# A change to a kernel

A Trainium2 kernel in raw Bass. Each change is traced through the code before it is run; then its result is given, and at the end why.

## The inputs

From the reference program:

~~~python
kernel_name = 'mk_conv_preact_d2_conv_nchw96_d9cb63'
~~~

The reference program's inputs, by name, type and shape:

~~~text
x: float32 [4, 96, 48, 48]
L0_conv_w1: float32 [192, 96]
L0_conv_b1: float32 [192]
L0_conv_w2: float32 [96, 192]
L0_conv_b2: float32 [96]
L0_conv_ln_w: float32 [96]
L0_conv_ln_b: float32 [96]
L1_conv_in_proj_w: float32 [384, 96]
L1_conv_conv_w: float32 [192, 1, 3, 3]
L1_conv_conv_b: float32 [192]
L1_conv_x_proj_w: float32 [4, 38, 192]
L1_conv_dt_proj_w: float32 [4, 192, 6]
L1_conv_dt_proj_b: float32 [4, 192]
L1_conv_A_log: float32 [4, 192, 16]
L1_conv_Ds: float32 [4, 192]
L1_conv_ln_g: float32 [192]
L1_conv_ln_b: float32 [192]
L1_conv_c1_w: float32 [384, 192, 1, 1]
L1_conv_c1_b: float32 [384]
L1_conv_bn1_g: float32 [384]
L1_conv_bn1_b: float32 [384]
L1_conv_bn1_m: float32 [384]
L1_conv_bn1_v: float32 [384]
L1_conv_c2_w: float32 [384, 1, 3, 3]
L1_conv_c2_b: float32 [384]
L1_conv_bn2_g: float32 [384]
L1_conv_bn2_b: float32 [384]
L1_conv_bn2_m: float32 [384]
L1_conv_bn2_v: float32 [384]
L1_conv_c3_w: float32 [96, 384, 1, 1]
L1_conv_c3_b: float32 [96]
L1_conv_se1_w: float32 [48, 96]
L1_conv_se1_b: float32 [48]
L1_conv_se2_w: float32 [96, 48]
L1_conv_se2_b: float32 [96]
~~~

## The kernel

This version passes the check below. Parts that the changes do not touch are left out, as marked.

~~~python
from contextlib import ExitStack
import concourse.bass as bass
from concourse import mybir
BATCH, C, H, W = 4, 96, 48, 48
L = H * W
E = 192
NSTATE = 16
RANK = 6
HALF_WIN = 6
ROWS = 8
CH = ROWS * W
NCH = L // CH
TQ_Y, TQ_X = 8, 16
KEY_Y, KEY_X = TQ_Y + 2 * HALF_WIN, TQ_X + 2 * HALF_WIN
KEYS = KEY_Y * KEY_X
KC = 4 * KEY_X
NKC = KEYS // KC
NT_Y, NT_X = H // TQ_Y, W // TQ_X
TILES = NT_Y * NT_X
PADW = W + 2
PADN = PADW * PADW
QS = 6
PC = L // 3
PC_CUTS = [(0, 512), (512, PC - 512)]
RUNS = 3 * QS
PIECES = RUNS * NSTATE
PASS = 3 * NSTATE
RING = 8
BLOCK = 4
Y_BANK, B_BANK, C_BANK = 0, 2, (4, 6)
DT_BANK = 6
DT_AT = (6, 10, 14)
CUBIC_AT, LOG1P_AT, CUMSUM_AT = 28, 32, 34
LN_1E12 = 27.631021115928547
CUB_SCALE = 3 ** -0.5
LOG_MARGIN = 6e-8
NEG = -1e30
XR = 2 * RANK
def key_origin(i, j):
    return (min(max(TQ_Y * i - HALF_WIN, 0), H - KEY_Y), min(max(TQ_X * j - HALF_WIN, 0), W - KEY_X))
def kind(i, n):
    return 0 if i == 0 else (2 if i == n - 1 else 1)
PACK = [("ident", 128), ("gmean", C), ("mean96", C), ("sum96", C), ("mean192", 128),
# ... lines 44 to 49 left out
BACK = [("c1a", 2 * E), ("c1bm", 2 * E), ("c3", 3 * C), ("se1", E // 4), ("se2", E // 2)]
def columns(table):
    at, out = 0, {}
    for name, width in table:
        out[name] = (at, width)
        at += width
    return out, at
PCOL, PWIDTH = columns(PACK)
BCOL, BWIDTH = columns(BACK)
XPM = 96 + XR
XPW = 3 * 4 * XPM
class Signal:
    def __init__(self, ctx, nc, name, per=1):
        self.sem = ctx.enter_context(nc.semaphore(name))
        self.per = per
    def at(self, b, k=None):
        return b * self.per + (self.per if k is None else k)
def build(nc, x, pack, back, xpw, masks, maskq, sels, out):
    f32, bf16 = mybir.dt.float32, mybir.dt.bfloat16
    ALU, ACT, AX = mybir.AluOpType, mybir.ActivationFunctionType, mybir.AxisListType
    with ExitStack() as ctx:
        def sb(name, shape, dt=f32):
            return ctx.enter_context(nc.sbuf_tensor(name, shape, dt))
        def sig(name, per=1):
            return Signal(ctx, nc, name, per)
        PK = sb("packed_weights", [128, PWIDTH])
        SEL = sb("state_selectors", [96, 3 * NSTATE * 128], bf16)
        MQ = sb("window_query_rows", [24, 128], bf16)
        X1 = sb("x_after_layer0", [C, L])
        XS = [sb(f"scan_input_{g}", [128, L]) for g in range(3)]
        PBC = sb("b_c_split_rows", [96, 4, L], bf16)
        RD = sb("dt_rows", [32 + XR, L])
        U = sb("work", [128, 5 * L + 2 * RING * PC + L])
        TW = sb("softplus_w", [128, L])
        TL = sb("softplus_l", [128, L])
        SM = sb("small", [128, 128])
        CARRY = sb("scan_state", [128, NSTATE])
        NA = sb("neg_a", [128, QS * NSTATE])
        PS = ctx.enter_context(nc.psum_tensor("psum", [128, 8, 512], f32))
        def w(name, rows=128, lo=0, n=None):
            at, width = PCOL[name]
            return PK[0:rows, at + lo:at + lo + (width - lo if n is None else n)]
        def wb(name, rows=128, lo=0, n=None):
            at, width = BCOL[name]
            return TW[0:rows, at + lo:at + lo + (width - lo if n is None else n)]
        def u(at, width=L, rows=128):
            return U[0:rows, at:at + width]
        def two_banks(bank):
            return PS[:, bank:bank + 2, :].rearrange("p a n -> p (a n)")[:, 0:PC]
        def piece_at(r):
            q, i = divmod(r, 3)
            return (2 - i if q % 2 else i) * PC
        def chunked(ap):
            return ap.rearrange("p (a b) -> p a b", b=CH)
        def image(ap):
            return ap.rearrange("p (h w) -> p h w", w=W)
        def half(h):
            return slice(h * L // 2, (h + 1) * L // 2)
        def ps3(rows, h, lo=0):
            return PS[lo:lo + rows, 3 * h:3 * h + 3, 0:CH]
        def image_t(ap):
            return ap.rearrange("p (w h) -> p h w", h=H)
        def ps6(rows, lo=0):
            return PS[lo:lo + rows, 0:NCH, 0:CH]
        def ps_rows(rows, lo=0):
            return ps6(rows, lo).rearrange("p a (r w) -> p a r w", w=W)
        def interior(pad):
            v = pad.rearrange("p (h w) -> p h w", w=PADW)[:, 1:1 + H, 1:1 + W]
            return v.rearrange("p (a r) w -> p a r w", r=ROWS)
        def one(name, rows=C, at=0):
            return w(name, rows, at, 1)
        def small(k, rows=C, n=1):
            return SM[0:rows, k:k + n]
        BN_STATS = 0
        MV, VC, DM, MG, STD, RSTD = 36, 38, 39, 40, 42, 44
# ... lines 125 to 127 left out
        CT = 104
        EPS5, ONE, CUBB, CUBC, LEAST = 120, 121, 122, 123, 124
        XG, XN, XL, SQ, NR, DD = (k * L for k in range(6))
        HID = [3 * L, 4 * L]
        at = 6 * L
        tile_at = {}
        for name, width in [("query", 128), ("keys", KEYS), ("rest", KEYS), ("exp", KEYS), ("wts", KEYS),
                            ("keysT", NKC * C), ("wtsT", NKC * 128), ("diag", 128)]:
            tile_at[name] = (at, width)
            at += 2 * width
        assert at <= 11 * L
        def tb(name, t, rows=128):
            a, width = tile_at[name]
            return u(a + (t % 2) * width, width, rows)
        MK = PBC[0:24, 0:3, :].rearrange("p a n -> p (a n)")[:, 0:9 * KEYS]
        X0 = XS[0][0:C, :]
        FG = 0
        PAD = [L, L + PADN]
        FDIAG = L + 2 * PADN
        ACC = FDIAG + 9 * 128
        R1 = 0
        T2 = ACC + L
        mid = u(T2, L // 2, 96).bitcast(bf16)
        G = [k * PC for k in range(RING)]
        A = [(RING + k) * PC for k in range(RING)]
        top = 2 * RING * PC
        DL = [top, top + L]
        CS = [top + 2 * L, top + 3 * L]
        UX = top + 4 * L
        YS = top + 5 * L
        XP = YS
        assert T2 + L // 2 <= top
        YA, YB, SA, SBQ, SD = (k * L for k in range(5))
        PAD2 = [5 * L + k * PADN for k in range(3)]
        ZG = PAD2[2] + PADN
        BDIAG = ZG + L
        assert BDIAG + 9 * 128 <= 6 * L + 2 * RING * PC
        MIX = [4 * L, 3 * L, 2 * L]
        T3, OUT = 0, L
        loaded = sig("weights_loaded")
        ready = sig("constants_ready")
        x_free = sig("x_plane_free")
        x_in, mask_in, xpw_in, back_in, stored = (sig(n) for n in
                                                  ("x_in", "masks_in", "xpw_in", "back_weights_in", "stored"))
        gn_stat, gn_mv, gn_mean, gn_mg, gn_dev, gn_vc, gn_var, gn_std, gn_rstd, xg_ready = (
            sig(n, p) for n, p in (("gn_stats", 2 * NCH), ("gn_channel", 2), ("gn_mean", 2), ("gn_mean_sb", 2),
                                   ("gn_dev", 2), ("gn_second", 2), ("gn_var", 2), ("gn_std", 2),
                                   ("gn_rstd", 2), ("gn_out", 2)))
        sq_ready, ssq_ready, nrm_ln, nrm_inv, xn_ready = (sig(n) for n in (
            "squares", "norm2_psum", "norm_ln", "norm_inv", "unit_vectors"))
        mu_ready, dev_ready, dsq_ready, lvar_ready, lvar_ln, linv, lnorm = (sig(n) for n in (
            "ln0_mean", "ln0_dev", "ln0_dev2", "ln0_var", "ln0_var_ln", "ln0_inv", "ln0_scaled"))
        q_ready, k_ready, s_ready, kt_psum, kt_sb, m8_ready, rest_ready, nm_ready, z_ready, exp_ready, exp2_ready, \
            wts_ready, rz_ready, diag_ready, wt_psum, wt_sb, agg_psum, enh_ready = (
                sig(n, TILES) for n in ("queries_copied", "keys_copied", "sims_psum", "keysT_psum", "keysT_sb",
                                        "top8", "rest_of_sims", "neg_max", "exp_sum", "exp_all", "exp_rest",
                                        "weights", "sum_inv", "diag_ready", "weightsT_psum", "weightsT_sb",
                                        "agg_psum", "enhanced"))
        hid_psum, hid_ready, ffn_psum, x1_part, x1_ready = (sig(n, p) for n, p in (
            ("hidden_psum", 4), ("hidden", 4), ("ffn_psum", 2), ("x1_partial", 1), ("x1", 1)))
        pad_zero, fdiag, xi_psum, xi_pad, conv_psum, xs_ready = (sig(n, p) for n, p in (
            ("pads_zero", 1), ("conv_diag", 1), ("xi_psum", 4), ("xi_padded", 4), ("conv_psum", 1),
            ("scan_inputs", 4)))
        xp_psum, hi_ready, r1_ready, mid_ready, mid_placed, lo_ready, rd_ready = (sig(n, p) for n, p in (
            ("x_proj_psum", 8), ("split_hi", 8), ("split_rest", 8), ("split_mid", 8), ("split_mid_placed", 8),
            ("split_lo", 8), ("dt_rows_ready", 4)))
        dt_psum, dt_sb, sp_abs, sp_exp, sp_square, sp_ln, sp_quad, sp_cubic, sp_log1p, dlt_ready, cs_ready, \
            ux_ready = (sig(n, p) for n, p in (
                ("dt_psum", QS * 3), ("dt_raw", QS * 3), ("softplus_abs", QS), ("softplus_exp", QS),
                ("softplus_square", QS), ("softplus_ln", QS), ("softplus_quadratic", QS), ("softplus_cubic", QS),
                ("softplus_log1p", QS), ("dlt", QS), ("dlt_cumsum", QS), ("dlt_x", QS)))
        a_ready, g_ready, gu_ready, b_full, b_used, scanned, carried, c_full, ch_ready, y_added = (
            sig(n, PIECES) for n in ("decay", "guard", "guard_dlt_x", "b_in_psum", "b_used", "scanned",
                                     "state_saved", "c_in_psum", "c_h", "y_added"))
        y_out = sig("y_run_out", RUNS)
        ys_psum, ys_sb, ymu_psum, yd_ready, ysq_ready, yvar_psum, yvar_ln, yinv, yunit = (
            sig(n, p) for n, p in (("ys_psum", 2), ("ys", 2), ("y_mean", 1), ("y_dev", 2), ("y_dev2", 2),
                                   ("y_var", 1), ("y_var_ln", 1), ("y_inv", 1), ("y_unit", 2)))
        zg_ready, z_psum, u_ready, pad2_zero, bdiag, c1_psum, c1_pad, c2_psum, mix_ready, c3_psum, t3_ready = (
            sig(n, p) for n, p in (("z_input", 1), ("z_psum", 2), ("gated", 2), ("pads2_zero", 1),
                                   ("conv2_diag", 1), ("c1_psum", 6), ("c1_padded", 6), ("c2_psum", 2),
                                   ("c2_out", 4), ("c3_psum", 2), ("c3_out", 1)))
        ftap, btap = sig("conv_taps", 8), sig("conv2_taps", 16)
        fconv, bconv = sig("conv_sum", 1), sig("conv2_sum", 2)
        tmean, se1_psum, se1_ready, se2_psum, se2_ready, se_plus, out_ready = (sig(n) for n in (
            "t_mean", "se1_psum", "se1_out", "se2_psum", "se2_out", "se_factor", "out_ready"))
        settled = {e.engine: sig(f"settled_{k}") for k, e in
                   enumerate((nc.sync, nc.gpsimd, nc.scalar, nc.vector))}
        setup_v, setup_a = sig("setup_vector"), sig("setup_scalar")
        LOADS = 3 * 16
        CONSTS = 2
        def alone(eng, *waits):
            for signal, count in waits:
                eng.wait_ge(signal.sem, count)
            eng.sem_inc(settled[eng.engine].sem, 1)
        block = ctx.enter_context(nc.Block())
        @block.sync
        def _(sp):
            sp.dma_start(PK[:, :], pack).then_inc(loaded.sem, 16)
            sp.dma_start(SEL[:, :], sels).then_inc(loaded.sem, 16)
            sp.dma_start(MQ[:, :], maskq).then_inc(loaded.sem, 16)
            with sp.Fori(0, BATCH) as b:
                alone(sp, (x_free, x_free.at(b)))
                sp.dma_start(X0, x[bass.ds(b * C, C), :]).then_inc(x_in.sem, 16)
                sp.dma_start(MK, masks).then_inc(mask_in.sem, 16)
                sp.wait_ge(x1_ready.sem, x1_ready.at(b))
                sp.dma_start(u(XP, XPW), xpw).then_inc(xpw_in.sem, 16)
                sp.wait_ge(y_out.sem, y_out.at(b))
                sp.dma_start(TW[:, 0:BWIDTH], back).then_inc(back_in.sem, 16)
                sp.wait_ge(ys_psum.sem, ys_psum.at(b))
                sp.sem_inc(x_free.sem, 1)
            sp.wait_ge(stored.sem, 16 * (BATCH + 1))
        @block.gpsimd
        def _(pool):
            pool.sem_inc(x_free.sem, 1)
            pool.sem_inc(stored.sem, 16)
            pool.sem_inc(carried.sem, RING)
            pool.sem_inc(y_added.sem, RING)
            pool.sem_inc(ready.sem, 1)
            with pool.Fori(0, BATCH) as b:
                xn_img, xg_img = image(u(XN, L, C)), image(u(XG, L, C))
                def copies(t):
                    i, j = divmod(t, NT_X)
                    ky, kx = key_origin(i, j)
                    alone(pool, *([(kt_psum, kt_psum.at(b, t - 1))] if t >= 2 else []))
                    nc.gpsimd.tensor_copy(tb("query", t, C).rearrange("p (h w) -> p h w", w=TQ_X),
                                          xn_img[:, TQ_Y * i:TQ_Y * (i + 1), TQ_X * j:TQ_X * (j + 1)])\
                        .then_inc(q_ready.sem, 1)
                    nc.gpsimd.tensor_copy(tb("keys", t, C).rearrange("p (h w) -> p h w", w=KEY_X),
                                          xg_img[:, ky:ky + KEY_Y, kx:kx + KEY_X]).then_inc(k_ready.sem, 1)
                pool.wait_ge(xn_ready.sem, xn_ready.at(b))
                copies(0)
                for t in range(TILES):
                    if t + 1 < TILES:
                        copies(t + 1)
                    pool.wait_ge(exp2_ready.sem, exp2_ready.at(b, t + 1))
                    nc.gpsimd.tensor_tensor(tb("wts", t), tb("exp", t), tb("wts", t), ALU.subtract)\
                        .then_inc(wts_ready.sem, 1)
                alone(pool, (x1_ready, x1_ready.at(b)))
                nc.gpsimd.memset(u(PAD[0], 2 * PADN), 0.0).then_inc(pad_zero.sem, 1)
                def cubic(q):
                    pool.wait_ge(sp_quad.sem, sp_quad.at(b, q + 1))
                    nc.gpsimd.tensor_tensor(TW[:, :], TW[:, :], u(CS[q % 2]), ALU.mult).then_inc(sp_cubic.sem, 1)
                def save_state(r, n):
                    q, i = divmod(r, 3)
                    t = b * PIECES + r * NSTATE + n
                    k = n % RING
                    alone(pool, (scanned, t + 1))
                    last = G[k] + (0 if q % 2 else PC - 1)
                    nc.gpsimd.tensor_copy(CARRY[:, n:n + 1], U[:, last:last + 1]).then_inc(carried.sem, 1)
                cubic(0)
                pending = []
                for r in range(RUNS):
                    q, i = divmod(r, 3)
                    if i == 0:
                        pool.wait_ge(dlt_ready.sem, dlt_ready.at(b, q + 1))
                        if q >= 1:
                            pool.wait_ge(gu_ready.sem, gu_ready.at(b, r * NSTATE))
                        nc.gpsimd.tensor_tensor(u(UX), u(DL[q % 2]), XS[q // 2][:, :], ALU.mult)\
                            .then_inc(ux_ready.sem, 1)
                        pool.wait_ge(ux_ready.sem, ux_ready.at(b, q + 1))
                    at = piece_at(r)
                    for n in range(NSTATE):
                        t = b * PIECES + r * NSTATE + n
                        if q + 1 < QS and i * NSTATE + n == CUBIC_AT:
                            cubic(q + 1)
                        pool.wait_ge(g_ready.sem, t + 1)
                        gk = u(G[n % RING], PC)
                        nc.gpsimd.tensor_tensor(gk, gk, u(UX + at, PC), ALU.mult).then_inc(gu_ready.sem, 1)
                        pending.append((r, n))
                        if len(pending) > 3:
                            save_state(*pending.pop(0))
                for r, n in pending:
                    save_state(r, n)
                alone(pool, (ys_psum, ys_psum.at(b, 1)))
                nc.gpsimd.memset(u(PAD2[0], 3 * PADN), 0.0).then_inc(pad2_zero.sem, 1)
        @block.scalar
        def _(act):
            f = nc.scalar.activation
            act.wait_ge(loaded.sem, LOADS)
            act.wait_ge(setup_v.sem, 1)
            f(small(CT, 128, 3), w("bn1v"), ACT.Sqrt, bias=small(EPS5, 128)).then_inc(setup_a.sem, 1)
            f(small(CT + 3, 128, 3), w("bn2v"), ACT.Sqrt, bias=small(EPS5, 128)).then_inc(setup_a.sem, 1)
            f(NA[:, :], w("alog"), ACT.Copy, scale=-1.0).then_inc(setup_a.sem, 1)
            act.wait_ge(ready.sem, CONSTS)
            act.wait_ge(setup_a.sem, 3)
            with act.Fori(0, BATCH) as b:
                def group_norm(l):
                    act.wait_ge(gn_var.sem, gn_var.at(b, l + 1))
                    f(small(STD), PS[0:C, 7, 1:2], ACT.Sqrt, bias=small(EPS5)).then_inc(gn_std.sem, 1)
                def inverse_root(dst, src, bias, ln, done):
                    f(chunked(dst), src, ACT.Ln, bias=bias).then_inc(ln.sem, 1)
                    act.wait_ge(ln.sem, ln.at(b))
                    f(dst, dst, ACT.Exp, scale=-0.5).then_inc(done.sem, 1)
                group_norm(0)
                act.wait_ge(xg_ready.sem, xg_ready.at(b, 1))
                f(u(SQ, L, C), u(XG, L, C), ACT.Square).then_inc(sq_ready.sem, 1)
                act.wait_ge(ssq_ready.sem, ssq_ready.at(b))
                inverse_root(u(NR, L, C), ps6(C), small(LEAST), nrm_ln, nrm_inv)
                act.wait_ge(dev_ready.sem, dev_ready.at(b))
                f(u(SQ, L, C), u(DD, L, C), ACT.Square).then_inc(dsq_ready.sem, 1)
                act.wait_ge(lvar_ready.sem, lvar_ready.at(b))
                act.wait_ge(xn_ready.sem, xn_ready.at(b))
                inverse_root(u(NR, L, C), ps6(C), small(EPS5), lvar_ln, linv)
                for t in range(TILES):
                    p = t % 2
                    m8, nm = small(T_M8 + 8 * p, 128, 8), small(T_NM + p, 128)
                    act.wait_ge(m8_ready.sem, m8_ready.at(b, t + 1))
                    f(nm, m8[:, 0:1], ACT.Copy, scale=-1.0).then_inc(nm_ready.sem, 1)
                    act.wait_ge(nm_ready.sem, nm_ready.at(b, t + 1))
                    if t >= 2:
                        act.wait_ge(rz_ready.sem, rz_ready.at(b, t - 1))
                    f(small(T_E8 + 8 * p, 128, 8), m8, ACT.Exp, bias=nm,
                      accum_out=small(T_Z + p, 128)).then_inc(z_ready.sem, 1)
                    act.wait_ge(rest_ready.sem, rest_ready.at(b, t + 1))
                    if t >= 2:
                        act.wait_ge(wts_ready.sem, wts_ready.at(b, t - 1))
                    f(tb("exp", t).rearrange("p (a n) -> p a n", a=2), PS[:, 2 * p:2 * p + 2, 0:KEYS // 2],
                      ACT.Exp, bias=nm).then_inc(exp_ready.sem, 1)
                    if t >= 2:
                        act.wait_ge(wt_psum.sem, wt_psum.at(b, t - 1))
                    f(tb("wts", t), tb("rest", t), ACT.Exp, bias=nm).then_inc(exp2_ready.sem, 1)
                    act.wait_ge(kt_psum.sem, kt_psum.at(b, t + 1))
                    if t >= 2:
                        act.wait_ge(agg_psum.sem, agg_psum.at(b, t - 1))
                    f(tb("keysT", t, KC), PS[0:KC, 6, 0:NKC * C], ACT.Copy).then_inc(kt_sb.sem, 1)
                for k in range(2):
                    for h in range(2):
                        act.wait_ge(hid_psum.sem, hid_psum.at(b, 2 * k + h + 1))
                        f(chunked(u(HID[k] + h * L // 2, L // 2, C)), ps3(C, h), ACT.Relu, bias=one("b1", C, k))\
                            .then_inc(hid_ready.sem, 1)
                group_norm(1)
                act.wait_ge(pad_zero.sem, pad_zero.at(b))
                for k in range(2):
                    for h in range(2):
                        act.wait_ge(xi_psum.sem, xi_psum.at(b, 2 * k + h + 1))
                        f(interior(u(PAD[k], PADN))[:, 3 * h:3 * h + 3], ps_rows(128)[:, 3 * h:3 * h + 3],
                          ACT.Copy).then_inc(xi_pad.sem, 1)
                act.wait_ge(fconv.sem, fconv.at(b))
                f(XS[2][0:64, :], u(ACC, L, 64), ACT.Silu, bias=one("convb", 64, 1)).then_inc(xs_ready.sem, 1)
                f(image_t(XS[2][64:128, :]), image(U[64:128, ACC:ACC + L]), ACT.Silu,
                  bias=PK[64:128, PCOL["convb"][0] + 1:PCOL["convb"][0] + 2]).then_inc(xs_ready.sem, 1)
                act.wait_ge(conv_psum.sem, conv_psum.at(b))
                f(chunked(XS[0][:, :]), ps6(128), ACT.Silu, bias=one("convb", 128, 0)).then_inc(xs_ready.sem, 1)
                f(XS[1][:, :].rearrange("p (w a r) -> p a r w", a=NCH, r=ROWS), ps_rows(128), ACT.Silu,
                  bias=one("convb", 128, 0)).then_inc(xs_ready.sem, 1)
                def raw_dt(q, j, bank):
                    act.wait_ge(dt_psum.sem, dt_psum.at(b, q * 3 + j + 1))
                    f(u(DL[q % 2] + j * PC, PC), two_banks(bank), ACT.Identity,
                      bias=one("dtb", 128, q)).then_inc(dt_sb.sem, 1)
                def softplus_abs(q):
                    p = q % 2
                    act.wait_ge(dt_sb.sem, dt_sb.at(b, (q + 1) * 3))
                    if q >= 2:
                        act.wait_ge(cs_ready.sem, cs_ready.at(b, q - 1))
                    f(u(CS[p]), u(DL[p]), ACT.Abs).then_inc(sp_abs.sem, 1)
                def softplus_exp(q):
                    act.wait_ge(sp_abs.sem, sp_abs.at(b, q + 1))
                    f(u(CS[q % 2]), u(CS[q % 2]), ACT.Exp, scale=-1.0).then_inc(sp_exp.sem, 1)
                def softplus_square(q):
                    act.wait_ge(sp_exp.sem, sp_exp.at(b, q + 1))
                    if q >= 1:
                        act.wait_ge(dlt_ready.sem, dlt_ready.at(b, q))
                    f(TW[:, :], u(CS[q % 2]), ACT.Square, bias=small(CUBB, 128), scale=CUB_SCALE)\
                        .then_inc(sp_square.sem, 1)
                    act.wait_ge(sp_square.sem, sp_square.at(b, q + 1))
                    f(TW[:, :], TW[:, :], ACT.Identity, bias=small(CUBC, 128)).then_inc(sp_quad.sem, 1)
                def softplus_ln(q):
                    act.wait_ge(sp_exp.sem, sp_exp.at(b, q + 1))
                    f(TL[:, :], u(CS[q % 2]), ACT.Ln, bias=small(ONE, 128)).then_inc(sp_ln.sem, 1)
# ... lines 398 to 423 left out
                for r in range(RUNS):
# ... lines 425 to 429 left out
                    def decay(n):
                        t = b * PIECES + r * NSTATE + n
                        act.wait_ge(y_added.sem, t + 1)
                        f(u(A[n % RING], PC), u(DL[q % 2] + at, PC), ACT.Exp,
                          scale=NA[:, q * NSTATE + n:q * NSTATE + n + 1]).then_inc(a_ready.sem, 1)
                    def guard(n):
                        t = b * PIECES + r * NSTATE + n
                        act.wait_ge(carried.sem, t + 1)
                        if r * NSTATE + n >= RING:
                            act.wait_ge(ch_ready.sem, ch_ready.at(b, r * NSTATE + n + 1 - RING))
                        f(u(G[n % RING], PC), u(CS[q % 2] + at, PC), ACT.Sigmoid,
                          scale=NA[:, q * NSTATE + n:q * NSTATE + n + 1], bias=small(LNC, 128))\
                            .then_inc(g_ready.sem, 1)
# ... lines 443 to 458 left out
                act.wait_ge(y_out.sem, y_out.at(b))
                act.wait_ge(carried.sem, carried.at(b) + RING)
                act.wait_ge(ys_psum.sem, ys_psum.at(b, 1))
                f(chunked(u(YA)), ps6(128), ACT.Identity, bias=small(DSUM, 128)).then_inc(ys_sb.sem, 1)
                act.wait_ge(ys_psum.sem, ys_psum.at(b, 2))
                f(chunked(u(YB, L, 64)), ps6(64), ACT.Identity, bias=small(DSUM + 1, 64)).then_inc(ys_sb.sem, 1)
                act.wait_ge(yd_ready.sem, yd_ready.at(b, 1))
                f(u(SA), u(YA), ACT.Square).then_inc(ysq_ready.sem, 1)
                act.wait_ge(yd_ready.sem, yd_ready.at(b, 2))
                f(u(SBQ, L, 64), u(YB, L, 64), ACT.Square).then_inc(ysq_ready.sem, 1)
                act.wait_ge(yvar_psum.sem, yvar_psum.at(b))
                inverse_root(u(SD), ps6(128), small(EPS5, 128), yvar_ln, yinv)
                act.wait_ge(pad2_zero.sem, pad2_zero.at(b))
                for k in range(3):
                    for h in range(2):
                        act.wait_ge(c1_psum.sem, c1_psum.at(b, 2 * k + h + 1))
                        f(interior(u(PAD2[k], PADN))[:, 3 * h:3 * h + 3], ps_rows(128)[:, 3 * h:3 * h + 3],
                          ACT.Relu, bias=small(B1C + k, 128), scale=small(S1 + k, 128)).then_inc(c1_pad.sem, 1)
# ... lines 477 to 493 left out
                f(small(SE2), PS[0:C, 7, 3:4], ACT.Sigmoid, bias=one("se2b")).then_inc(se2_ready.sem, 1)
                alone(act, (out_ready, out_ready.at(b)))
                act.dma_start(out[bass.ds(b * C, C), :], u(OUT, L, C)).then_inc(stored.sem, 16)
        @block.tensor
        def _(pe):
# ... lines 499 to 501 left out
            pe.wait_ge(ready.sem, CONSTS)
            def plane(lhs_rhs, rows, done, lo=0, halves=None):
                for c in range(NCH):
                    if halves is not None and c % 3 == 0:
                        if c == 3:
                            last.then_inc(done.sem, 1)
                        if halves:
                            signal, count = halves[c // 3]
                            pe.wait_ge(signal.sem, count)
                    for k, (lhs, rhs) in enumerate(lhs_rhs):
                        last = mm(PS[lo:lo + rows, c, 0:CH], lhs, rhs(c), start=(k == 0),
                                  stop=(k == len(lhs_rhs) - 1))
                last.then_inc(done.sem, 1)
            def cut(ap):
                return lambda c: ap[:, c * CH:(c + 1) * CH]
            def turned(ap):
                v = ap.rearrange("p (w h) -> p h w", h=H)
                return lambda c: v[:, c * ROWS:(c + 1) * ROWS, :]
            def taps(pad, diag):
                v = pad.rearrange("p (h w) -> p h w", w=PADW)
                return [(diag[:, k * 128:(k + 1) * 128],
                         lambda c, k=k: v[:, c * ROWS + k // 3:c * ROWS + k // 3 + ROWS, k % 3:k % 3 + W])
                        for k in range(9)]
            with pe.Fori(0, BATCH) as b:
                def group_norm(l):
                    pe.wait_ge(gn_mv.sem, gn_mv.at(b, l + 1))
                    mm(PS[0:C, 7, 0:1], w("gmean", C), small(MV), start=True, stop=True).then_inc(gn_mean.sem, 1)
                    pe.wait_ge(gn_vc.sem, gn_vc.at(b, l + 1))
                    mm(PS[0:C, 7, 1:2], w("gmean", C), small(VC), start=True, stop=True).then_inc(gn_var.sem, 1)
                group_norm(0)
                pe.wait_ge(sq_ready.sem, sq_ready.at(b))
                plane([(w("sum96", C), cut(u(SQ, L, C)))], C, ssq_ready)
                pe.wait_ge(nrm_ln.sem, nrm_ln.at(b))
                plane([(w("mean96", C), cut(u(XG, L, C)))], C, mu_ready)
                pe.wait_ge(dsq_ready.sem, dsq_ready.at(b))
                plane([(w("mean96", C), cut(u(SQ, L, C)))], C, lvar_ready)
                xn_img = image(u(XN, L, C))
                pe.wait_ge(mask_in.sem, b * 16 + 16)
# ... lines 540 to 585 left out
                for k in range(2):
                    plane([(w("w1", C, k * C, C), cut(u(XL, L, C)))], C, hid_psum,
                          halves=[(hid_ready, hid_ready.at(b, h + 1)) for h in range(2)] if k else ())
                plane([(w("w2", C, k * C, C), cut(u(HID[k], L, C))) for k in range(2)], C, ffn_psum,
                      halves=[(hid_ready, hid_ready.at(b, h + 3)) for h in range(2)])
                group_norm(1)
                pe.wait_ge(xg_ready.sem, xg_ready.at(b, 2))
                plane([(w("in_a", C), cut(u(FG, L, C)))], 128, xi_psum, halves=())
                plane([(w("in_b", C), cut(u(FG, L, C)))], 128, xi_psum,
                      halves=[(xi_pad, xi_pad.at(b, h + 1)) for h in range(2)])
                pe.wait_ge(xi_pad.sem, xi_pad.at(b))
                pe.wait_ge(fdiag.sem, fdiag.at(b))
                plane(taps(u(PAD[0], PADN), u(FDIAG, 9 * 128)), 128, conv_psum)
                pe.wait_ge(xs_ready.sem, xs_ready.at(b, 4))
                pe.wait_ge(xpw_in.sem, b * 16 + 16)
                def dt_product(q, j, bank):
                    g, s = divmod(q, 2)
                    for c0, cw in PC_CUTS:
                        last = mm(PS[:, bank + c0 // 512, 0:cw],
                                  PK[32 * s:32 * s + XR, PCOL["dtw"][0] + g * 128:PCOL["dtw"][0] + (g + 1) * 128],
                                  RD[32 * s:32 * s + XR, j * PC + c0:j * PC + c0 + cw], start=True, stop=True)
                    last.then_inc(dt_psum.sem, 1)
                for j in range(8):
                    k, h = divmod(j, 2)
                    m = XPM if k % 2 == 0 else 96
                    if j >= 2:
                        pe.wait_ge(r1_ready.sem, r1_ready.at(b, j - 1))
                        if k % 2 == 1:
                            pe.wait_ge(rd_ready.sem, rd_ready.at(b, j - 1 if k == 1 else j - 3))
                    for c in range(3 * h, 3 * h + 3):
                        for g in range(3):
                            last = mm(PS[0:m, c, 0:CH], u(XP + (g * 4 + k) * XPM, m),
                                      XS[g][:, c * CH:(c + 1) * CH], start=(g == 0), stop=(g == 2))
                    last.then_inc(xp_psum.sem, 1)
                    if 2 <= j < 5:
                        if j == 2:
                            pe.wait_ge(rd_ready.sem, rd_ready.at(b, 2))
                        else:
                            pe.wait_ge(dt_sb.sem, dt_sb.at(b, j - 2))
                        dt_product(0, j - 2, DT_BANK)
                def broadcast(r, n, which, bank, done):
                    g, s = divmod(r // 3, 2)
                    at = piece_at(r)
                    for c0, cw in PC_CUTS:
                        last = mm(PS[:, bank + c0 // 512, 0:cw],
                                  SEL[:, (g * NSTATE + n) * 128:(g * NSTATE + n + 1) * 128],
                                  PBC[:, 2 * s + which, at + c0:at + c0 + cw], start=True, stop=True)
                    last.then_inc(done.sem, 1)
                pe.wait_ge(lo_ready.sem, lo_ready.at(b))
                pe.wait_ge(mid_placed.sem, mid_placed.at(b))
                pe.wait_ge(dt_sb.sem, dt_sb.at(b, 3))
                broadcast(0, 0, 0, B_BANK, b_full)
                broadcast(0, 0, 1, C_BANK[0], c_full)
                def add_y(t):
                    r, n = divmod(t, NSTATE)
                    pe.wait_ge(ch_ready.sem, ch_ready.at(b, t + 1))
                    if n == 0 and r >= 1:
                        pe.wait_ge(y_out.sem, y_out.at(b, r))
                    for c0, cw in PC_CUTS:
                        last = mm(PS[:, Y_BANK + c0 // 512, 0:cw], ident,
                                  u(A[n % RING] + c0, cw), start=(n == 0), stop=(n == NSTATE - 1),
                                  skip_group_check=True)
                    last.then_inc(y_added.sem, 1)
                late_c = None
                for t in range(PIECES - 1):
                    r, n = divmod(t, NSTATE)
                    q, i = divmod(r, 3)
                    r1, n1 = divmod(t + 1, NSTATE)
                    pe.wait_ge(b_used.sem, b_used.at(b, t + 1))
                    broadcast(r1, n1, 0, B_BANK, b_full)
                    if late_c:
                        piece, count = late_c
                        pe.wait_ge(dt_sb.sem, dt_sb.at(b, count))
                        broadcast(*divmod(piece, NSTATE), 1, C_BANK[piece % 2], c_full)
                        late_c = None
                    if t >= 1:
                        add_y(t - 1)
                    if q + 1 < QS and t % PASS in DT_AT:
                        j = DT_AT.index(t % PASS)
                        dt_product(q + 1, j, C_BANK[(n + 1) % 2])
                        late_c = (t + 1, (q + 1) * 3 + j + 1)
                    else:
                        broadcast(r1, n1, 1, C_BANK[(t + 1) % 2], c_full)
                add_y(PIECES - 2)
                add_y(PIECES - 1)
                pe.wait_ge(y_out.sem, y_out.at(b))
                plane([(ident, cut(XS[0][:, :])), (ident, turned(XS[1][:, :]))], 128, ys_psum)
                pe.wait_ge(ys_sb.sem, ys_sb.at(b, 1))
                plane([(ident[:, 0:64], cut(XS[2][:, :])), (ident[:, 64:128], turned(XS[2][:, :]))], 64, ys_psum)
                pe.wait_ge(ys_sb.sem, ys_sb.at(b, 2))
                plane([(w("mean192"), cut(u(YA))), (w("mean192", 64), cut(u(YB, L, 64)))], 128, ymu_psum)
                pe.wait_ge(yd_ready.sem, yd_ready.at(b))
                pe.wait_ge(ysq_ready.sem, ysq_ready.at(b))
                plane([(w("mean192"), cut(u(SA))), (w("mean192", 64), cut(u(SBQ, L, 64)))], 128, yvar_psum)
                pe.wait_ge(yvar_ln.sem, yvar_ln.at(b))
                pe.wait_ge(zg_ready.sem, zg_ready.at(b))
                plane([(w("z_a", C), cut(u(ZG, L, C)))], 128, z_psum)
                pe.wait_ge(u_ready.sem, u_ready.at(b, 1))
                plane([(w("z_b", C), cut(u(ZG, L, C)))], 64, z_psum)
                pe.wait_ge(u_ready.sem, u_ready.at(b, 2))
                pe.wait_ge(back_in.sem, b * 16 + 16)
                for k in range(3):
                    plane([(wb("c1a", 128, k * 128, 128), cut(u(YA))),
                           (wb("c1bm", 64, k * 128, 128), cut(u(YB, L, 64)))], 128, c1_psum,
                          halves=[(c1_pad, c1_pad.at(b, 2 * k + h - 1)) for h in range(2)] if k else ())
                pe.wait_ge(c1_pad.sem, c1_pad.at(b))
                pe.wait_ge(bdiag.sem, bdiag.at(b))
                plane(taps(u(PAD2[2], PADN), u(BDIAG, 9 * 128)), 128, c2_psum, halves=())
                plane([(wb("c3", 128, k * C, C), cut(u(MIX[k]))) for k in range(3)], C, c3_psum,
                      halves=[(mix_ready, mix_ready.at(b, h + 3)) for h in range(2)])
                pe.wait_ge(tmean.sem, tmean.at(b))
                mm(PS[0:E // 4, 7, 2:3], wb("se1", C), small(TMEAN), start=True, stop=True)\
                    .then_inc(se1_psum.sem, 1)
                pe.wait_ge(se1_ready.sem, se1_ready.at(b))
                mm(PS[0:C, 7, 3:4], wb("se2", E // 4), small(SE1, E // 4), start=True, stop=True)\
                    .then_inc(se2_psum.sem, 1)
        @block.vector
        def _(dve):
            v = nc.vector
            v.memset(small(EPS5, 128), 1e-5)
            v.memset(small(ONE, 128), 1.0)
            v.memset(small(CUBB, 128), -0.75 * CUB_SCALE)
            v.memset(small(CUBC, 128), 13 / 16)
            v.memset(small(LEAST, 128), 1e-36)
            v.memset(small(LNC, 128), LN_1E12).then_inc(setup_v.sem, 1)
            dve.wait_ge(loaded.sem, LOADS)
            dve.wait_ge(setup_a.sem, 3)
            steps = 1
            for k, (cb, g, bb, m, sc, off) in enumerate((("c1b", "bn1g", "bn1b", "bn1m", S1, B1C),
                                                         ("c2b", "bn2g", "bn2b", "bn2m", S2, B2C))):
                inv, dif = small(CT + 6, 128, 3), small(CT + 9, 128, 3)
                v.reciprocal(inv, small(CT + 3 * k, 128, 3)).then_inc(setup_v.sem, 1)
                v.tensor_tensor(dif, w(cb), w(m), ALU.subtract).then_inc(setup_v.sem, 1)
                steps += 2
                dve.wait_ge(setup_v.sem, steps)
                v.tensor_tensor(small(sc, 128, 3), w(g), inv, ALU.mult).then_inc(setup_v.sem, 1)
                steps += 1
                dve.wait_ge(setup_v.sem, steps)
                v.tensor_tensor(dif, dif, small(sc, 128, 3), ALU.mult).then_inc(setup_v.sem, 1)
                steps += 1
                dve.wait_ge(setup_v.sem, steps)
                v.tensor_tensor(small(off, 128, 3), dif, w(bb), ALU.add).then_inc(setup_v.sem, 1)
                steps += 1
                dve.wait_ge(setup_v.sem, steps)
            v.tensor_reduce(small(DSUM, 128, 2), w("ds").rearrange("p (a k) -> p a k", k=4), AX.X, ALU.add)\
                .then_inc(ready.sem, 1)
            dve.wait_ge(ready.sem, CONSTS)
            with dve.Fori(0, BATCH) as b:
                def group_norm(l, src, dst):
                    stats = small(BN_STATS, C, 6 * NCH).rearrange("p (a k) -> p a k", k=6)
                    for c in range(NCH):
                        v.bn_stats(stats[:, c, :], src[:, c * CH:(c + 1) * CH]).then_inc(gn_stat.sem, 1)
                    alone(dve, (gn_stat, gn_stat.at(b, (l + 1) * NCH)))
                    v.bn_aggr(small(MV, C, 2), stats).then_inc(gn_mv.sem, 1)
                    dve.wait_ge(gn_mean.sem, gn_mean.at(b, l + 1))
                    v.tensor_copy(small(MG + l), PS[0:C, 7, 0:1]).then_inc(gn_mg.sem, 1)
                    dve.wait_ge(gn_mg.sem, gn_mg.at(b, l + 1))
                    v.tensor_tensor(small(DM), small(MV), small(MG + l), ALU.subtract).then_inc(gn_dev.sem, 1)
                    dve.wait_ge(gn_dev.sem, gn_dev.at(b, l + 1))
                    v.scalar_tensor_tensor(out=small(VC), in0=small(DM), scalar=small(DM), in1=small(MV + 1),
                                           op0=ALU.mult, op1=ALU.add).then_inc(gn_vc.sem, 1)
                    dve.wait_ge(gn_std.sem, gn_std.at(b, l + 1))
                    v.reciprocal(small(RSTD + l), small(STD)).then_inc(gn_rstd.sem, 1)
                    dve.wait_ge(gn_rstd.sem, gn_rstd.at(b, l + 1))
                    v.tensor_scalar(dst, src, small(MG + l), small(RSTD + l), ALU.subtract, ALU.mult)\
                        .then_inc(xg_ready.sem, 1)
                dve.wait_ge(x_in.sem, b * 16 + 16)
                group_norm(0, X0, u(XG, L, C))
                dve.wait_ge(mu_ready.sem, mu_ready.at(b))
                dve.wait_ge(xg_ready.sem, xg_ready.at(b, 1))
                v.tensor_tensor(chunked(u(DD, L, C)), chunked(u(XG, L, C)), ps6(C), ALU.subtract)\
                    .then_inc(dev_ready.sem, 1)
                dve.wait_ge(nrm_inv.sem, nrm_inv.at(b))
                dve.wait_ge(stored.sem, b * 16 + 16)
                v.scalar_tensor_tensor(out=u(XN, L, C), in0=u(NR, L, C), scalar=1e12, in1=u(XG, L, C),
                                       op0=ALU.min, op1=ALU.mult).then_inc(xn_ready.sem, 1)
                dve.wait_ge(linv.sem, linv.at(b))
                v.scalar_tensor_tensor(out=u(XL, L, C), in0=u(DD, L, C), scalar=one("ln0w"), in1=u(NR, L, C),
                                       op0=ALU.mult, op1=ALU.mult).then_inc(lnorm.sem, 1)
                dve.wait_ge(lnorm.sem, lnorm.at(b))
                xl_img = image(u(XL, L, C))
                for t in range(TILES + 1):
                    if t < TILES:
                        p = t % 2
                        sims = PS[:, 2 * p:2 * p + 2, 0:KEYS // 2]
                        m8 = small(T_M8 + 8 * p, 128, 8)
                        alone(dve, (s_ready, s_ready.at(b, t + 1)), *([(z_ready, z_ready.at(b, t - 1))] if t >= 2 else []))
                        v.max(m8, sims).then_inc(m8_ready.sem, 1)
                        alone(dve, (m8_ready, m8_ready.at(b, t + 1)), *([(exp2_ready, exp2_ready.at(b, t - 1))] if t >= 2 else []))
                        v.match_replace(out=tb("rest", t).rearrange("p (a n) -> p a n", a=2), in_to_replace=m8,
                                        in_values=sims, imm_value=NEG).then_inc(rest_ready.sem, 1)
# ... lines 777 to 805 left out
                def diagonals(at, weights, done):
                    v.tensor_tensor(u(at, 9 * 128).rearrange("p (k m) -> p k m", k=9),
                                    w("ident").unsqueeze(1).broadcast_to([128, 9, 128]),
                                    weights.unsqueeze(2).broadcast_to([128, 9, 128]), ALU.mult)\
                        .then_inc(done.sem, 1)
                def depthwise(acc, pad, weights, lo, tap, done):
                    pv = pad.rearrange("p (h w) -> p h w", w=PADW)
                    for k in range(9):
                        src, wk = pv[:, k // 3:k // 3 + H, k % 3:k % 3 + W], weights[:, k:k + 1]
                        if k == 0:
                            v.tensor_scalar(image(acc), src, wk, None, ALU.mult).then_inc(tap.sem, 1)
                        else:
                            dve.wait_ge(tap.sem, tap.at(b, lo + k))
                            v.scalar_tensor_tensor(out=image(acc), in0=src, scalar=wk, in1=image(acc),
                                                   op0=ALU.mult, op1=ALU.add)\
                                .then_inc(tap.sem if k < 8 else done.sem, 1)
# ... lines 822 to 841 left out
                def log1p(q):
                    dve.wait_ge(sp_cubic.sem, sp_cubic.at(b, q + 1))
                    dve.wait_ge(sp_ln.sem, sp_ln.at(b, q + 1))
                    v.scalar_tensor_tensor(out=TL[:, :], in0=TL[:, :], scalar=LOG_MARGIN, in1=TW[:, :],
                                           op0=ALU.add, op1=ALU.min).then_inc(sp_log1p.sem, 1)
                def dlt_and_cumsum(q):
                    p = q % 2
                    dve.wait_ge(sp_log1p.sem, sp_log1p.at(b, q + 1))
                    v.scalar_tensor_tensor(out=u(DL[p]), in0=u(DL[p]), scalar=0.0, in1=TL[:, :],
                                           op0=ALU.max, op1=ALU.add).then_inc(dlt_ready.sem, 1)
                    dve.wait_ge(dlt_ready.sem, dlt_ready.at(b, q + 1))
                    d, o = u(DL[p]), u(CS[p])
                    if q % 2:
                        d, o = d[:, ::-1], o[:, ::-1]
                    v.tensor_tensor_scan(o, d, d, 0.0, ALU.add, ALU.max).then_inc(cs_ready.sem, 1)
                def y_run(r):
                    at = piece_at(r)
                    dve.wait_ge(y_added.sem, b * PIECES + (r + 1) * NSTATE + RING)
                    if r // 3 % 2 == 0:
                        v.tensor_copy(u(YS + at, PC), two_banks(Y_BANK)).then_inc(y_out.sem, 1)
                    else:
                        dve.wait_ge(y_out.sem, y_out.at(b, 3 * (r // 3)))
                        v.tensor_tensor(XS[r // 6][:, at:at + PC], u(YS + at, PC), two_banks(Y_BANK), ALU.add)\
                            .then_inc(y_out.sem, 1)
                log1p(0)
                dlt_and_cumsum(0)
                def times_b(t):
                    gk = u(G[t % RING], PC)
                    dve.wait_ge(gu_ready.sem, gu_ready.at(b, t + 1))
                    dve.wait_ge(b_full.sem, b_full.at(b, t + 1))
                    v.tensor_tensor(gk, gk, two_banks(B_BANK), ALU.mult).then_inc(b_used.sem, 1)
                times_b(0)
                for r in range(RUNS):
                    q, i = divmod(r, 3)
                    for n in range(NSTATE):
                        t = r * NSTATE + n
                        gk, ak = u(G[n % RING], PC), u(A[n % RING], PC)
                        dve.wait_ge(b_used.sem, b_used.at(b, t + 1))
                        dve.wait_ge(a_ready.sem, a_ready.at(b, t + 1))
                        if i > 0:
                            dve.wait_ge(carried.sem, b * PIECES + t - NSTATE + 1 + RING)
                        hk, dk = (gk[:, ::-1], ak[:, ::-1]) if q % 2 else (gk, ak)
                        v.tensor_tensor_scan(hk, dk, hk, CARRY[:, n:n + 1] if i > 0 else 0.0, ALU.mult, ALU.add)\
# ... lines 885 to 896 left out
                y_run(RUNS - 1)
                dve.wait_ge(ys_psum.sem, ys_psum.at(b, 1))
                v.tensor_scalar(u(ZG, L, C), X1[:, :], small(MG + 1), small(RSTD + 1), ALU.subtract, ALU.mult)\
                    .then_inc(zg_ready.sem, 1)
                diagonals(BDIAG, w("c2w", 128, 18, 9), bdiag)
                dve.wait_ge(ymu_psum.sem, ymu_psum.at(b))
                v.tensor_tensor(chunked(u(YA)), chunked(u(YA)), ps6(128), ALU.subtract).then_inc(yd_ready.sem, 1)
                v.tensor_tensor(chunked(u(YB, L, 64)), chunked(u(YB, L, 64)), ps6(64), ALU.subtract)\
                    .then_inc(yd_ready.sem, 1)
                dve.wait_ge(yinv.sem, yinv.at(b))
                parts = ((YA, 128, 0), (YB, 64, 1))
                for at, rows, k in parts:
                    v.scalar_tensor_tensor(out=u(at, L, rows), in0=u(at, L, rows), scalar=one("lng", rows, k),
# ... lines 910 to 925 left out
def kernel(**inputs):
# ... lines 927 to 935 left out
    def put(table, arr, name, value, lo=0, row=0):
        value = value.reshape(value.shape[0], -1)
        at, width = table[name]
        assert lo + value.shape[1] <= width
        arr[row:row + value.shape[0], at + lo:at + lo + value.shape[1]] = value
    def P(name, value, lo=0, row=0):
        put(PCOL, pk, name, value, lo, row)
    P("ident", np.eye(128, dtype=np.float32))
    same = (np.arange(C)[:, None] // 3 == np.arange(C)[None, :] // 3)
    P("gmean", np.where(same, np.float32(1 / 3), np.float32(0)))
    P("mean96", np.full((C, C), 1 / 96, np.float32))
    P("sum96", np.ones((C, C), np.float32))
    P("mean192", np.full((128, 128), 1 / 192, np.float32))
    P("w1", l0["w1"].T)
    P("w2", l0["w2"][:, 0:C].T)
# ... lines 951 to 994 left out
    put(BCOL, bk, "c1a", c1[0:128])
    put(BCOL, bk, "c1bm", c1[128:192])
    put(BCOL, bk, "c3", l1["c3_w"].reshape(C, 3, 128).transpose(2, 1, 0))
    put(BCOL, bk, "se1", l1["se1_w"].T)
# ... lines 999 to 1040 left out
    args = [nc.dram_tensor(f"in_{n}", v.shape, mybir.dt.from_np(v.dtype), kind="ExternalInput").ap()
            for n, v in arrays.items()]
    out = nc.dram_tensor("out", (BATCH * C, L), mybir.dt.float32, kind="ExternalOutput").ap()
# ... lines 1044 to 1047 left out
~~~

## The check

Each version is built for the chip and then run in the instruction-level simulator with its race detector on. The run must end, and the outputs must be finite and agree with the reference within bounds. A version can fail by a data race, a semaphore race, a deadlock, NaN or inf, wrong values, a read of memory that it has not written, or a refusal by the build. The simulator fills memory that was never written with NaN and refuses most reads of bytes that still belong to an earlier tile.

## Change 1, to the kernel above

~~~diff
--- before.py
+++ after.py
@@ -207,6 +207,7 @@
             sig(n, p) for n, p in (("z_input", 1), ("z_psum", 2), ("gated", 2), ("pads2_zero", 1),
                                    ("conv2_diag", 1), ("c1_psum", 6), ("c1_padded", 6), ("c2_psum", 2),
                                    ("c2_out", 4), ("c3_psum", 2), ("c3_out", 1)))
+        low_zero = sig("second_group_rows_zero", 2)
         ftap, btap = sig("conv_taps", 8), sig("conv2_taps", 16)
         fconv, bconv = sig("conv_sum", 1), sig("conv2_sum", 2)
         tmean, se1_psum, se1_ready, se2_psum, se2_ready, se_plus, out_ready = (sig(n) for n in (
@@ -299,7 +300,11 @@
                             save_state(*pending.pop(0))
                 for r, n in pending:
                     save_state(r, n)
-                alone(pool, (ys_psum, ys_psum.at(b, 1)))
+                alone(pool, (ys_psum, ys_psum.at(b, 1)), (carried, carried.at(b) + RING))
+                nc.gpsimd.memset(U[64:128, YB:YB + L], 0.0).then_inc(low_zero.sem, 1)
+                alone(pool, (low_zero, low_zero.at(b, 1)))
+                nc.gpsimd.memset(U[64:128, SBQ:SBQ + L], 0.0).then_inc(low_zero.sem, 1)
+                alone(pool, (low_zero, low_zero.at(b, 2)))
                 nc.gpsimd.memset(u(PAD2[0], 3 * PADN), 0.0).then_inc(pad2_zero.sem, 1)
         @block.scalar
         def _(act):
@@ -673,10 +678,11 @@
                 pe.wait_ge(ys_sb.sem, ys_sb.at(b, 1))
                 plane([(ident[:, 0:64], cut(XS[2][:, :])), (ident[:, 64:128], turned(XS[2][:, :]))], 64, ys_psum)
                 pe.wait_ge(ys_sb.sem, ys_sb.at(b, 2))
-                plane([(w("mean192"), cut(u(YA))), (w("mean192", 64), cut(u(YB, L, 64)))], 128, ymu_psum)
+                pe.wait_ge(low_zero.sem, low_zero.at(b))
+                plane([(w("mean192"), cut(u(YA))), (w("mean192"), cut(u(YB)))], 128, ymu_psum)
                 pe.wait_ge(yd_ready.sem, yd_ready.at(b))
                 pe.wait_ge(ysq_ready.sem, ysq_ready.at(b))
-                plane([(w("mean192"), cut(u(SA))), (w("mean192", 64), cut(u(SBQ, L, 64)))], 128, yvar_psum)
+                plane([(w("mean192"), cut(u(SA))), (w("mean192"), cut(u(SBQ)))], 128, yvar_psum)
                 pe.wait_ge(yvar_ln.sem, yvar_ln.at(b))
                 pe.wait_ge(zg_ready.sem, zg_ready.at(b))
                 plane([(w("z_a", C), cut(u(ZG, L, C)))], 128, z_psum)
@@ -686,7 +692,7 @@
                 pe.wait_ge(back_in.sem, b * 16 + 16)
                 for k in range(3):
                     plane([(wb("c1a", 128, k * 128, 128), cut(u(YA))),
-                           (wb("c1bm", 64, k * 128, 128), cut(u(YB, L, 64)))], 128, c1_psum,
+                           (wb("c1bm", 128, k * 128, 128), cut(u(YB)))], 128, c1_psum,
                           halves=[(c1_pad, c1_pad.at(b, 2 * k + h - 1)) for h in range(2)] if k else ())
                 pe.wait_ge(c1_pad.sem, c1_pad.at(b))
                 pe.wait_ge(bdiag.sem, bdiag.at(b))
~~~

### Trace

1. The diff, in order.
 - A new `low_zero = sig("second_group_rows_zero", 2)` adds one semaphore with two increments per batch.
 - GpSimd tail: the `alone` wait gains `(carried, carried.at(b) + RING)`. Two memsets are added on partitions 64 to 127, at `YB` and `SBQ`, each followed by an `alone` on `low_zero`.
 - TensorE, mean: a wait on `low_zero.at(b)` is added, and the second operand pair widens from 64 to 128 rows of `mean192` and `YB`.
 - TensorE, variance: the same widening on `SBQ`.
 - TensorE, c1: `wb("c1bm", 128, ...)` and `u(YB)` replace the 64-row forms.

2. Addresses. L = 2304 and PC = 768. `YB` is columns 2304 to 4608, `SBQ` is 6912 to 9216, and `SD` is 9216 to 11520. `PAD2` begins at 11520. The ring has `G[k]` = 768k, so `YB` covers G[3], G[4] and G[5]. `A[k]` = 6144 + 768k, so `SBQ` covers A[1], A[2] and A[3]. The memset slices are 64 partitions by 2304 columns, inside U (26112 columns). They are fp32 in SBUF, which GpSimd may write.

3. Can the first memset overwrite a G slot still in use? G is written by ScalarE (`guard`), GpSimd (`gu_ready`) and VectorE (`times_b`, scan), and read for the `ch_ready` product and by `save_state`. TensorE issues the first ys plane after `pe.wait_ge(y_out.sem, y_out.at(b))`. The last `y_run` waits for `b * PIECES + 18 * 16 + 8`, which is all 288 `y_added` of the batch plus the initial 8. Each `add_y` waits for `ch_ready` of its piece. So `ys_psum.at(b, 1)` = 2b + 1 implies every scan and every product is finished.

4. `save_state` is outside that chain for the last pieces. It reads column `last` of G on GpSimd, and the Trainium skill says that consecutive Pool instructions do not synchronise the cores. The new wait covers this. `carried` starts at 8 and gains 288 per batch, so the target is 296 for b = 0, 584 for b = 1 and 1160 for b = 3. These are exactly the totals after the drained `pending` list, and all increments precede the wait in program order. It can be met, and only once all copies are complete.

5. Can the second memset overwrite an A slot still being read? A is written by `decay` and by the c_h product, and read by the scan and by `add_y`. All of these precede the last `y_added`, then `y_out`, then `ys_psum`. Closed by the same chain, for every batch.

6. Neighbours at the same time. After `ys_psum` 1, ScalarE writes `YA` (0 to 2304), which is disjoint in columns. Its `YB` write is `u(YB, L, 64)`, partitions 0 to 63, against 64 to 127 for the memset. `YB` is squared into `u(SBQ, L, 64)`, again the lower partitions. VectorE writes `ZG` at 19020 and `BDIAG` at 21324. None overlaps.

7. Who writes the newly read bytes before each read? For the mean, rows 0 to 63 of `YB` come from `ys_sb` 2, and rows 64 to 127 from the memset. `low_zero.at(b)` is 2b + 2: 2 for b = 0, 4 for b = 1 and 8 for b = 3. Both memsets of that batch are needed to reach it, since the previous batches give only 2b. For the variance, `SBQ` upper rows are zero by that same wait, already passed in TensorE's order; lower rows come with `ysq_ready`.

8. Do the upper `YB` rows stay zero until c1? The printed writers after the mean are the `yd_ready` subtraction with `u(YB, L, 64)` and the tensor op on `parts = ((YA, 128, 0), (YB, 64, 1))` with `rows`. Both stop at partition 63. The gating after it is left out, so its row count is not shown; the printed `z_b` product fills 64 PSUM rows and the tuple gives 64. Nothing printed writes partitions 64 to 127 there.

9. The stationary side. `mean192` is `np.full((128, 128), 1 / 192)`, so its upper 64 rows are finite and multiply zero. `c1bm` gets 64 rows by `put`, and `TW[:, 0:BWIDTH]` is loaded on all 128 partitions (BWIDTH = 1200, under 2304), behind `back_in` at b * 16 + 16. The allocation of `bk` is left out; any finite content times zero adds zero. Values therefore stay 192 channels' sums, as before. Both operands start at partition 0, and each product still fills 384 fp32 columns of one bank.

10. Does anything overwrite the wider reads too early? `MIX[1]` is 3L = 6912, on top of `SBQ`. `MIX` results derive from c1 pads, hence from `c1_psum`, which TensorE produces after the variance plane. `OUT` = L and the next batch's `XN` = L lie on `YB`, rows 0 to 95, so partitions 64 to 95 are newly shared. `OUT` depends on c3 and the gate, later than c1 on TensorE, and matmuls complete in program order by the Trainium skill. `XN` waits for `stored` at b * 16 + 16, which for b = 1 is 32: the seed 16 plus the first store. That closes the reuse. The next `SQ` at 3L follows `out_ready` on ScalarE's own queue.

11. Can a cycle form? TensorE waits for `low_zero`; GpSimd needs only `ys_psum` 2b + 1 and its own `carried` and `low_zero`. The first ys plane comes before TensorE's new wait. ScalarE waits for `pad2_zero` only after it has given `ys_sb`, `ysq_ready` and `yinv`, and the memset of the pads depends on none of them. No cycle.

12. Semaphores. Only GpSimd increments `low_zero`, once per memset, and a wait separates the two increments, so 2b + 1 and 2b + 2 each have one meaning. The printed declarations add up to about 127 semaphores against the 256 on the core, of which some are reserved. The `settled` increments have no waiter.

13. Weighing. No fault follows from the printed lines. The riskiest access is the GpSimd memset over G[3] to G[5] while state copies might still read them. It is closed by `(carried, carried.at(b) + RING)` together with `ys_psum.at(b, 1)`. The next riskiest is the TensorE read of the upper rows, closed by `pe.wait_ge(low_zero.sem, low_zero.at(b))`. What remains open is the left-out gating and the fill of `bk`. The forecast is a pass.

Verdict before the run: it passes the check (chance of passing: 92 in 100).

### Result

The version passed the check. It also gave the right result on a Trainium2 chip.

## Why change 1 passed

A near version failed with a data race:

~~~text
RaceCondition: Serialization hazard (Pool instruction with Q7 core 4 writing SBUF partitions 64-79 then Pool instruction with Q7 core 0 writing SBUF partitions 64-79): the earlier instruction is Pool instruction #648 and engine Pool is only synchronized with Pool instructions through #644 when the current instruction issues; two Q7 cores both reading, or both writing, the same 16 SBUF partitions at the same time can corrupt data and hang the Pool engine (seen on trn2 hardware). Make the Pool engine wait for the earlier instruction's completion before it issues the current one.
Earlier instruction:
[cut]
~~~

From that version to this one:

~~~diff
--- before.py
+++ after.py
@@ -301,7 +301,9 @@
                 for r, n in pending:
                     save_state(r, n)
-                alone(pool, (ys_psum, ys_psum.at(b, 1)))
+                alone(pool, (ys_psum, ys_psum.at(b, 1)), (carried, carried.at(b) + RING))
                 nc.gpsimd.memset(U[64:128, YB:YB + L], 0.0).then_inc(low_zero.sem, 1)
+                alone(pool, (low_zero, low_zero.at(b, 1)))
                 nc.gpsimd.memset(U[64:128, SBQ:SBQ + L], 0.0).then_inc(low_zero.sem, 1)
+                alone(pool, (low_zero, low_zero.at(b, 2)))
                 nc.gpsimd.memset(u(PAD2[0], 3 * PADN), 0.0).then_inc(pad2_zero.sem, 1)
         @block.scalar
~~~

The easiest place to break is the Pool queue, where operand start partitions change. The last `save_state` copy covers `CARRY` from partition 0, so core 4 serves partitions 64-79. The memset of `U[64:128, YB:YB + L]` starts at 64, so core 0 serves them.

The rule comes from the message: two Q7 cores both writing the same 16 partitions need a completion wait on the Pool engine between them. The Trainium skill's GPSIMD page adds that consecutive Pool instructions are not a barrier between cores.

The near version waited only for `ys_psum`, which does not cover the last state copies. Its message names core 4, then core 0, so the pair is likely the last `CARRY` copy (#648) and the first new memset.

`(carried, carried.at(b) + RING)` closes it: 8 + 288 = 296 in batch 0, met only when every copy is complete. The opposite change of start, from the `SBQ` memset to the one of `PAD2`, is closed by `low_zero.at(b, 2)`. The wait on `low_zero.at(b, 1)` separates two memsets that both start at 64. Which of these two waits is needed alone was not run.

The trace in hindsight. The forecast was right. Step 4 decided it: the state copies lie outside the `ys_psum` chain, and the `carried` target of 296, 584 and 1160 is met only by all of them. It argued from a G column still being read, while the message concerns two cores writing the same partitions. Steps 4 and 12 missed the change of core map between start 0 and start 64, and so why `low_zero.at(b, 2)` stands before the `PAD2` memset. Steps 8 and 9 rested on the left-out gating and the left-out allocation of `bk`; the pass settles both for this check and this chip run.

To carry over. When a Pool instruction with another start partition is added, check that a completion wait or an explicit drain stands between it and each earlier or later Pool instruction that, like it, reads the same partitions or, like it, writes them, on both sides, even where the columns or tensors differ.
